# A change to a kernel

A Trainium2 kernel in raw Bass. Each change is traced through the code before it is run; then its result is given, and at the end why.

## The inputs

The reference program's inputs, by name, type and shape:

~~~text
L0_attn_a_x: float32 [8, 256, 128]
L0_attn_a_Mq: float32 [128, 512]
L0_attn_a_Mk: float32 [128, 512]
L0_attn_a_Mv: float32 [128, 128]
L0_attn_b_wq: float32 [128, 128]
L0_attn_b_w_down: float32 [128, 64]
L0_attn_b_wk_up: float32 [64, 128]
L0_attn_b_wv_up: float32 [64, 128]
L0_attn_b_wo: float32 [128, 128]
L0_ffn_w_gate: float32 [128, 8]
L0_ffn_b_gate: float32 [8]
L0_ffn_W1: float32 [8, 128, 512]
L0_ffn_b1: float32 [8, 512]
L0_ffn_W2: float32 [8, 512, 128]
L0_ffn_b2: float32 [8, 128]
~~~

## The kernel

This version passes the check below. Parts that the changes do not touch are left out, as marked.

~~~python
from contextlib import ExitStack
import numpy as np
import concourse.bass as bass
from concourse import mybir
ALU = mybir.AluOpType
ACT = mybir.ActivationFunctionType
AX = mybir.AxisListType
F32 = mybir.dt.float32
BF16 = mybir.dt.bfloat16
I32 = mybir.dt.int32
U32 = mybir.dt.uint32
P = 128
D = 128
B = 8
T = 256
# ... lines 16 to 28 left out
HB = 16
DB = D // HB
LAT = 64
PAGE = 32
NPG = T // PAGE
SCALE_B = float(1.0 / np.sqrt(np.float32(DB)))
MASKED = -1e30
class Chain:
    def __init__(self, eng, sem):
        self.eng, self.sem, self.base, self.k = eng, sem, 0, 0
    def inc(self, ins):
        ins.then_inc(self.sem, 1)
        self.k += 1
    def wait(self):
        self.eng.wait_ge(self.sem, self.base + self.k)
    def link(self, ins):
        self.inc(ins)
        self.wait()
    def restart(self, base):
        self.base, self.k = base, 0
def build(nc, x_in, Mq_in, Mk_in, Mv_in, wq_in, wdown_in, wkup_in, wvup_in, wo_in,
          wg_in, bg_in, W1_in, b1_in, W2_in, b2_in, cst_in, sel_in, out, xs_dram):
    with ExitStack() as ctx:
        def sb(name, shape, dt=F32):
            return ctx.enter_context(nc.sbuf_tensor(name, shape, dt))
        def sem(name):
            return ctx.enter_context(nc.semaphore(name))
# ... lines 56 to 60 left out
        def const(name):
            a, b = CST[name]
            return cst[:, a:b]
# ... lines 64 to 71 left out
        xb = sb("xb", [D, 2, T])
        QT = sb("QT", [P, 2, HA, P])
# ... lines 74 to 76 left out
        E = sb("E", [P, 4, 2, 2, T])
# ... lines 78 to 88 left out
        zeros = sb("zeros", [P, D])
# ... lines 90 to 113 left out
        xg = sb("xg", [P, 2, D])
        xgT = sb("xgT", [D, 2, P])
        hb = sb("hb", [P, 2, MLP])
# ... lines 117 to 123 stand in the diff
        wkv = sb("wkv", [LAT, 2 * D])
        wo = sb("wo", [D, D])
        latT = sb("latT", [LAT, T])
# ... lines 127 to 129 left out
        qs = sb("qs", [P, 2, 2, HB, 64], BF16)
        ks = sb("ks", [P, 2, 2, HB, 64], BF16)
        vst = sb("vst", [P, 2, 2, D])
# ... lines 133 to 140 stand in the diff
        spare = OT[:, :, :, :, :].rearrange("p h j s i -> p (h j s i)").rearrange("p (k u c) -> p k u c", k=2, u=2)
        att, attT = spare[:, 0, :, :], spare[:, 1, :, :]
        qT = QT[:, :, :, :].rearrange("p a j t -> p (a j t)").bitcast(BF16).rearrange(
            "p (a n t) -> p a n t", a=2, t=T)
        kT = keys[:, :].bitcast(BF16).rearrange("p (a n h t) -> p a n h t", a=2, h=2, t=T)
        Eb = E[:, :, :, :, :].rearrange("p s h c q -> p (s h c q)")[:, 0:2 * 3 * 512].rearrange(
            "p (a k c) -> p a k c", a=2, c=512)
        pb = [ctx.enter_context(nc.psum_tensor(f"bank{i}", [P, 512], F32)) for i in range(4)]
        S4 = ctx.enter_context(nc.psum_tensor("S4", [P, 4, 512], F32))
        S = [S4[:, 0:2, :], S4[:, 2:4, :]]
# ... lines 151 to 171 left out
        for n in range(2):
            ffn.append({k: sem(f"f{n}_{k}") for k in
                        ("logits", "chain", "chain1", "chain2", "exp", "counts", "rank", "totals", "pos", "go",
                         "table", "scat0", "scat1",
                         "in0", "in1", "xt", "xgT", "h", "hb", "ht", "hT", "y", "yo",
                         "out0", "out1", "x")})
# ... lines 178 to 184 stand in the diff
        w_loaded = sem("w_loaded")
        pool_const = sem("pool_const")
# ... lines 187 to 196 stand in the diff
            return n == 3 or (n == 1 and isinstance(c, int) and c >= B - 2)
        def normed(n, c, p):
            if own(n, c):
                return yg[:, 2 * c:2 * c + 2, :]
            return xnb[:, p, :, :]
        def waits(eng, s, value):
            if not isinstance(value, int) or value > 0:
                eng.wait_ge(s, value)
        def live(tile):
            return not isinstance(tile, int) or 0 <= tile < SLOTS
        def there(b):
            return not isinstance(b, int) or 0 <= b < B
        def b_rounds(eng, round_):
# ... lines 210 to 214 left out
            for b in range(5, B + 1):
# ... lines 216 to 219 left out
        def b_parts(eng, chain, p, k):
            def part(i, k):
                m = ((0, 2, 5), (0, 1, 4))[i][k]
                return (qs, ks)[i][:, p, :, :, 8 * m:8 * m + 8].rearrange("p u h d -> p (u h) d")
            def view(t, i):
                return t[:, i, :, :].rearrange("p u (h d) -> p (u h) d", d=DB)
            if k == 0:
                flat = [turn[:, j, :, :, :].rearrange("p i u c -> p (i u c)") for j in range(2)]
                chain.inc(eng.tensor_tensor(rest[:, :, :, :].rearrange("p i u c -> p (i u c)"), flat[0], flat[1], ALU.add))
            for i in range(2):
                if k == 0:
                    chain.inc(eng.tensor_tensor(part(i, 0), view(turn[:, 0, :, :, :], i), view(turn[:, 1, :, :, :], i),
                                                ALU.add))
                elif k == 1:
                    chain.inc(eng.tensor_tensor(part(i, 1), view(rest, i), part(i, 0), ALU.subtract))
                    chain.inc(eng.tensor_tensor(view(rest2, i), view(rest, i), part(i, 0), ALU.subtract))
                else:
                    chain.inc(eng.tensor_tensor(part(i, 2), view(rest2, i), part(i, 1), ALU.subtract))
# ... lines 238 to 253 left out
        def _(sp):
            for g in range(4):
                sp.dma_start(x[:, 4 * g:4 * g + 4, :], x_view[:, 4 * g:4 * g + 4, :]).then_inc(x_loaded[g], 16)
            sp.dma_start(cst[:, :], cst_in).then_inc(loaded, 16)
# ... lines 258 to 264 stand in the diff
            sp.dma_start(wkv[:, D:2 * D], wvup_in).then_inc(b_loaded, 16)
            sp.dma_start(wo[:, :], wo_in).then_inc(b_loaded, 16)
            sp.dma_start(wg[:, :], wg_in).then_inc(w_loaded, 16)
            sp.dma_start(bg[:, :], bg_in.unsqueeze(0).to_broadcast([P, NE])).then_inc(w_loaded, 16)
            sp.dma_start(W1[:, :, :], W1_in.rearrange("e d m -> d e m")).then_inc(w_loaded, 16)
            sp.dma_start(W2[:, :, :, :], W2_in.rearrange("e (c p) d -> p e c d", p=P)).then_inc(w_loaded, 16)
            sp.dma_start(b1[:, :, :], b1_in.unsqueeze(0).to_broadcast([P, NE, MLP])).then_inc(w_loaded, 16)
            sp.dma_start(b2[:, :, :], b2_in.unsqueeze(0).to_broadcast([P, NE, D])).then_inc(w_loaded, 16)
            sp.wait_ge(pool_const, 1)
            sp.dma_start(xs_dram.rearrange("(s p) d -> p s d", p=P),
                         zeros[:, :].unsqueeze(1).to_broadcast([P, ROWS // P, D])).then_inc(slots_zero, 16)
            def ffn_loads(n):
                f = ffn[n]
                sp.wait_ge(f["scat0"], 16 * NT // 2)
                sp.wait_ge(f["scat1"], 16 * NT // 2)
                sp.wait_ge(f["table"], 1)
                def load(s, par):
                    at = sp.value_load(row[0:1, bass.ds(s, 1)], min_val=0, max_val=ROWS - P)
                    waits(sp, f["xt"], s - 1)
                    sp.dma_start(xg[:, par, :], xs_dram[bass.ds(at, P), :]).then_inc(f[f"in{par}"], 16)
                load(0, 0)
                load(1, 1)
                with sp.Fori(1, SLOTS // 2) as k:
# ... lines 288 to 294 stand in the diff
                sp.dma_start(out_view[:, 2 * c:2 * c + 2, :], x[:, 2 * c:2 * c + 2, :]).then_inc(stored, 16)
            sp.wait_ge(stored, 16 * B)
        def evacuate_a(eng, p, i, bank):
            copy = eng.tensor_copy if eng.engine == mybir.EngineType.DVE else eng.copy
# ... lines 299 to 304 left out
            if i == 1:
                src = pb[bank][:, :].rearrange("p (j s i) -> p j s i", j=4, s=4)
                return copy(KH[:, p, :, j0:j0 + 4, :].rearrange("p s j i -> p j s i"), src)
            src = pb[bank][:, 0:HA * 32].rearrange("p (j c d) -> p j c d", j=HA, c=2)
            last = copy(Va[:, p, :, :].rearrange("p c (j d) -> p j c d", d=VA), src)
            return last
        @block.vector
        def _(dve):
# ... lines 313 to 321 left out
            def norm_apply(n, c, p):
                s = norm[n]
                dve.wait_ge(s["rstd"], c + 1)
                if own(n, c):
                    if n == 1:
                        dve.wait_ge(copied, len(copies))
                elif isinstance(c, int) and c < 2:
                    if n > 0:
                        dve.wait_ge(norm[n - 1]["xt"], B)
# ... lines 331 to 336 left out
                for u in range(2):
                    last = dve.tensor_scalar(normed(n, c, p)[:, u, :], x[:, bass.ds(c * 2 + u, 1), :].squeeze(1),
                                             mv[:, p, u, 0:1], rstd[:, p, u:u + 1], ALU.subtract, ALU.mult)
                last.then_inc(s["xn"], 1)
            def route_logits(n, c, p, bank):
# ... lines 342 to 357 left out
                dve.tensor_tensor(pair[:, :], onehot[:, 0, :], onehot[:, 1, :], ALU.add).then_inc(f["counts"], 1)
# ... lines 359 to 393 left out
            def a_step(b, hp, p, lag, nxt):
# ... lines 395 to 416 left out
                if hp == 2:
                    if there(b - 1): dve.wait_ge(a_x, b)
# ... lines 419 to 460 left out
            def ffn_table(n):
                f = ffn[n]
                chain = Chain(dve, f["chain"])
                link = chain.link
# ... lines 465 to 479 left out
                dve.scalar_tensor_tensor(out=row[:, :], in0=const("slots"), scalar=float(P), in1=row_f[:, :],
                                         op0=ALU.mult, op1=ALU.add).then_inc(f["table"], 1)
            def ffn_weights(n):
# ... lines 483 to 485 left out
                dve.wait_ge(f["exp"], 2)
                chain.link(dve.tensor_reduce(route_p[:, 1, :], lexp[:, :, :], AX.X, ALU.add))
                chain.link(dve.reciprocal(route_p[:, 0, :], route_p[:, 1, :]))
            def ffn_tiles(n):
                f = ffn[n]
                dve.wait_ge(f["table"], 1)
                def step(s, par, held):
                    if live(s):
                        e = dve.value_load(expert[0:1, bass.ds(s, 1)], min_val=0, max_val=NE - 1)
                    if live(s + 1):
                        dve.wait_ge(f["xt"], s + 2)
                        waits(dve, f["h"], s)
                        dve.tensor_copy(xgT[:, 1 - par, :], pb[0][:, 0:P]).then_inc(f["xgT"], 1)
                    if live(s):
                        dve.wait_ge(f["h"], s + 1)
                        waits(dve, f["ht"], s - 1)
                        dve.tensor_tensor(hb[:, par, :], S4[:, par, :], b1[:, bass.ds(e, 1), :].squeeze(1), ALU.add
                                          ).then_inc(f["hb"], 1)
                    if live(s - 2):
                        e2 = dve.value_load(expert[0:1, bass.ds(s - 2, 1)], min_val=0, max_val=NE - 1)
                        dve.wait_ge(f["y"], s - 1)
                        if isinstance(s, int):
                            waits(dve, f[f"out{par}"], 16 * ((s - 2) // 2))
                        else:
                            dve.wait_ge(f[f"out{par}"], (s - 2 - par) * 8)
                        dve.tensor_tensor(yo[:, par, :], pb[1 + par][:, 0:D], b2[:, bass.ds(e2, 1), :].squeeze(1),
                                          ALU.add).then_inc(f["yo"], 1)
                slot_steps(dve, step, SLOTS + 1)
            def ffn_add(n, c):
                f = ffn[n]
                dve.wait_ge(gathered[c], 32 * n + 32)
                for t in (2 * c, 2 * c + 1):
                    dve.scalar_tensor_tensor(out=x[:, t, :], in0=yg[:, t, :], scalar=route_p[:, 0, t:t + 1],
                                             in1=x[:, t, :], op0=ALU.mult, op1=ALU.add).then_inc(f["x"], 1)
            dve.wait_ge(ffn[0]["chain1"], 7 * B)
            dve.sem_inc(ffn[0]["exp"], 1)
# ... lines 522 to 524 left out
            def b_turn(b, i, src, done):
                dve.wait_ge(bs["latT"] if i == 0 else bs["v"], b + 1)
                cos = const("cos").rearrange("p (u d) -> p u d", u=2)
                sin = const("sin").rearrange("p (u r) -> p u r", u=2)
                for u in range(2):
                    v = src(u).rearrange("p (h d) -> p h d", d=DB)
                    o = [turn[:, k, i, u, :].rearrange("p (h d) -> p h d", d=DB) for k in range(2)]
                    c = cos[:, u, :].unsqueeze(1).to_broadcast([P, HB, DB])
                    sn = sin[:, u, 0:DB].unsqueeze(1).to_broadcast([P, HB, DB])
# ... lines 534 to 537 left out
            def b_kT(b, p, i):
                dve.wait_ge(bs["tk"], b * 2 + i + 1)
                src = pb[0][0:64, :].bitcast(BF16).rearrange("p (n t) -> p n t", n=4)
                dve.tensor_copy(kT[0:64, p, 4 * i:4 * i + 4, 0, :], src).then_inc(bs["kT"], 1)
            def b_repeat(b, p):
                dve.wait_ge(bs["split"], b + 1)
                waits(dve, bs["tk"], b * 2 - 2)
                for t, hi, mid in ((qs, (0, 1), (2, 3)), (ks, (0, 2), (1, 3))):
                    v = t[:, p, :, :, :].rearrange("p u h c -> p (u h) c")
                    dst = v[:, :, 8 * hi[1]:8 * hi[1] + 32].rearrange("p n (m d) -> p n m d", d=8)[:, :, 0:4:3, :]
                    dve.tensor_copy(dst, v[:, :, 0:8].unsqueeze(2).to_broadcast([P, 2 * HB, 2, 8]))
# ... lines 549 to 556 stand in the diff
                    dve.tensor_reduce(nm[:, 1, h0:h0 + 2], pb[2 + d][:, :].rearrange("p (h k) -> p h k", h=2),
                                      AX.X, ALU.max, negate=True).then_inc(bs["max"], 1)
                dve.wait_ge(bs["s"], (b * 4 + q) * 3 + 3)
                dve.tensor_reduce(nm[:, 0, 4 * q:4 * q + 4], S4[:, 3, :].rearrange("p (h k) -> p h k", h=4),
                                  AX.X, ALU.max, negate=True).then_inc(bs["max"], 1)
            def b_normal(b, u):
                dve.wait_ge(bs["on"], b * 2 + u + 1)
                o = pb[1][:, :].rearrange("p (h r) -> p h r", r=32)
                dve.reciprocal(rsum[:, u, :], o[:, :, DB]).then_inc(bs["rsum"], 1)
                dve.wait_ge(bs["rsum"], b * 2 + u + 1)
                waits(dve, bs["at"], b)
                dve.tensor_tensor(att[:, u, :].rearrange("p (h d) -> p h d", d=DB), o[:, :, 0:DB],
                                  rsum[:, u, :].unsqueeze(2).to_broadcast([P, HB, DB]), ALU.mult
                                  ).then_inc(bs["att"], 1)
# ... lines 571 to 578 left out
            def b_round(b, p):
                n, nn, nnn, l = there(b + 1), there(b + 2), there(b + 3), there(b - 1)
# ... lines 581 to 599 left out
                if n: b_max(b + 1, 0)
                if n: b_max(b + 1, 1)
# ... lines 602 to 605 left out
                if isinstance(b, int) and b == 7:
                    norm_apply(3, 5, 1)
                b_router(b, 1, (7,), router_second)
# ... lines 609 to 615 stand in the diff
                    dve.wait_ge(bs["at"], b)
                    dve.tensor_copy(attT[:, :, :], pb[1][:, 0:T].rearrange("p (u t) -> p u t", u=2)
                                    ).then_inc(bs["attT"], 1)
# ... lines 619 to 621 left out
                if n: b_max(b + 1, 3)
                if nnn: b_turn_k(b + 3)
                if l:
                    dve.wait_ge(bs["y"], b)
                    xs = x[:, bass.ds((b - 1) * 2, 2), :]
                    dve.tensor_tensor(xs, xs, pb[1][:, 0:T].rearrange("p (u c) -> p u c", u=2), ALU.add
# ... lines 628 to 640 left out
            for c in range(B + 1):
                if c < B:
# ... lines 643 to 657 left out
            norm_apply(3, B - 1, 1)
            for h in range(B, B + 2):
                router_first(1, h)
                router_second(1, h)
            dve.wait_ge(ffn[1]["chain1"], 7 * B)
            dve.sem_inc(ffn[1]["exp"], 1)
# ... lines 664 to 669 left out
        def _(act):
            def norm_out(n, c, p, bank):
                s = norm[n]
                act.wait_ge(s["xt"], c + 1)
                if n % 2:
                    dst = xnTb[:, p, :, :]
                elif c < 2:
                    dst = xb[:, c, :].rearrange("p (u t) -> p u t", u=2)
                else:
                    dst = xnT[:, 2 * c:2 * c + 2, :]
                act.copy(dst, bank[:, 0:T].rearrange("p (t c) -> p t c", t=2)).then_inc(s["xnT"], 1)
# ... lines 681 to 685 left out
            def a_step(b, hp, p, lag, nxt):
# ... lines 687 to 703 left out
                if isinstance(b, int) and 4 * b + hp < len(copies):
                    if 4 * b + hp == 0:
                        act.wait_ge(loaded, 64)
                        act.wait_ge(sel_loaded, 16)
                    act.copy(*copies[4 * b + hp]).then_inc(copied, 1)
# ... lines 709 to 720 left out
            def ffn_exp(n):
                f = ffn[n]
                act.wait_ge(f["exp"], 1)
                act.activation(lexp[:, :, :], lsub[:, :, :], ACT.Exp).then_inc(f["exp"], 1)
            def ffn_tiles(n):
                f = ffn[n]
                def step(s, par, held):
                    if live(s - 3):
                        at = act.value_load(row[0:1, bass.ds(s - 3, 1)], min_val=0, max_val=ROWS - P)
                    if live(s - 1):
                        act.wait_ge(f["ht"], s)
                        waits(act, f["y"], s - 2)
# ... lines 733 to 743 left out
            def b_latent(b):
                act.wait_ge(bs["p1"], b + 1)
                waits(act, bs["p2"], b)
                act.copy(latT[:, :], pb[0][0:LAT, T:2 * T]).then_inc(bs["latT"], 1)
            def b_v(b, p):
                act.wait_ge(bs["p2"], b + 1)
                src = pb[0][:, :].rearrange("p (u i h d) -> p u i h d", u=2, i=2, d=DB)
                waits(act, bs["vb"], b - 1)
                act.copy(vst[:, p, :, :].rearrange("p u (h d) -> p u h d", d=DB), src[:, :, 1, :, :]).then_inc(bs["v"], 1)
            def b_qT(b, p, i):
                act.wait_ge(bs["tq"], b * 2 + i + 1)
                src = pb[0][:, :].bitcast(BF16).rearrange("p (n t) -> p n t", n=4)
                act.copy(qT[:, p, 4 * i:4 * i + 4, :], src).then_inc(bs["qT"], 1)
            def b_kT(b, p, i):
                act.wait_ge(bs["tk"], b * 2 + i + 1)
                src = pb[0][64:128, :].bitcast(BF16).rearrange("p (n t) -> p n t", n=4)
                act.copy(kT[64:128, p, 4 * i:4 * i + 4, 1, :], src).then_inc(bs["kTa"], 1)
            def b_exp(b, q):
                act.wait_ge(bs["st"], b * 4 + q + 1)
                waits(act, bs["pv"], b * 4 + q - 1)
                act.activation(Eb[:, q % 2, :, :], S4[:, 0:3, :], ACT.Exp, scale=SCALE_B).then_inc(bs["exp"], 1)
            def b_outT(b, p, q):
                act.wait_ge(bs["pv"], b * 4 + q + 1)
                act.copy(OTb[:, p, q, :], pb[1][:, 0:T]).then_inc(bs["ot"], 1)
            def b_round(b, p):
                n, nnn, c, l = there(b + 1), there(b + 3), there(b), there(b - 1)
# ... lines 770 to 784 left out
                if c: b_outT(b, p, 1)
                if nnn: b_v(b + 3, 1 - p)
                if c: b_outT(b, p, 2)
# ... lines 788 to 796 stand in the diff
                    norm_out(3, h - 1, (h - 1) % 2, pb[2])
            for c in range(B):
                norm_out(2, c, c % 2, pb[2 + c % 2])
# ... lines 800 to 802 left out
            norm_out(3, B - 1, 1, pb[2])
# ... lines 804 to 806 left out
        def _(pool):
            pool.memset(zeros[:, :], 0.0).then_inc(pool_const, 1)
# ... lines 809 to 813 left out
            def inverse_deviation(n, c, p):
                s = norm[n]
                pool.wait_ge(s["mv"], c + 1)
                pool.tensor_tensor(rstd[:, p, :], mv[:, p, :, 1], consts[:, 0, :], ALU.add).then_inc(s["vareps"], 1)
# ... lines 818 to 824 left out
                    place = pos[:, 2 * c + u:2 * c + u + 1] if own(2 * n + 1, c) else posb[:, p, u:u + 1]
                    pool.indirect_dma_start(out=xs_dram, out_offset=bass.IndirectOffsetOnAxis(place, 0),
                                            in_=normed(2 * n + 1, c, p)[:, u, :], in_offset=None).then_inc(f[f"scat{p}"], 16)
# ... lines 828 to 835 stand in the diff
                                   zeros[:, :].unsqueeze(1).to_broadcast([P, 2, P]), ALU.add).then_inc(a_xb, 1)
            def a_values(g, q, p, reuse):
# ... lines 838 to 840 left out
                v = Va[:, p, :, :].unsqueeze(1).to_broadcast([P, 2, 2, HA * VA])
                r = rden[:, q, :].rearrange("p (h c) -> p h c", h=2).unsqueeze(3).to_broadcast([P, 2, 2, HA * VA])
                pool.tensor_tensor(vs[:, q, :, :, :], v, r, ALU.mult).then_inc(a_vs, 1)
            def a_batch(b, p, lag, ahead):
                for hp in range(4):
# ... lines 846 to 852 left out
                    if isinstance(b, int) and 4 * b + hp + 3 < B:
                        inverse_deviation(0, 4 * b + hp + 3, (hp + 3) % 2)
                    a_values(b * 4 + hp, hp, p, lag)
                    if hp == 1 and there(b - 3):
                        scatter(0, b - 3, 1 - p)
                    if hp == 2 and there(b - 1):
# ... lines 859 to 870 left out
            pool.wait_ge(a_scores, 4 * B)
            pool.memset(keys[:, :], 0.0).then_inc(bs["zero"], 1)
            pool.wait_ge(ffn[0]["totals"], 1)
            pool.memset(sofar[:, :], 0.0).then_inc(pool_const, 1)
            def gather(n, c):
                f = ffn[n]
                for t in (2 * c, 2 * c + 1):
                    pool.indirect_dma_start(out=yg[:, t, :], out_offset=None, in_=xs_dram,
# ... lines 879 to 885 left out
            for c in range(B + 1):
                if c < B:
# ... lines 888 to 890 left out
            def b_stage(b, p):
                pool.tensor_tensor(xb[:, p, :].rearrange("p (u t) -> p u t", u=2), xnT[:, bass.ds(b * 2, 2), :],
                                   zeros[:, :].unsqueeze(1).to_broadcast([P, 2, P]), ALU.add).then_inc(bs["xb"], 1)
            def b_split(b, p):
                chain = Chain(pool, bs["chain"])
                chain.restart((b - 1) * 9)
# ... lines 897 to 900 left out
                waits(pool, bs["tk"], b * 2 - 2)
                for k in range(3):
# ... lines 903 to 919 stand in the diff
                waits(pool, bs["pv"], b * 4 - 4)
                z = zeros[:, :].rearrange("p (h d) -> p h d", d=DB)
                for u in range(2):
                    last = pool.tensor_tensor(Vb[:, p, u, :, 0:DB], vst[:, p, u, :].rearrange("p (h d) -> p h d", d=DB), z,
                                              ALU.add)
                last.then_inc(bs["vb"], 1)
            def b_round(b, p):
# ... lines 927 to 929 left out
                if there(b + 1):
                    b_place_v(b + 1, 1 - p)
                if there(b + 2):
# ... lines 933 to 943 stand in the diff
                    inverse_deviation(3, 4, 0)
                    scatter(1, 1, 1)
# ... lines 946 to 953 left out
            pool.wait_ge(norm[2]["xnT"], B)
# ... lines 955 to 960 left out
            for c in range(B):
                gather(1, c)
        @block.tensor
        def _(pe):
            def norm_transpose(n, c, p, bank):
                s = norm[n]
                pe.wait_ge(s["xn"], c + 1)
                if n % 2 == 0 and not (n == 0 and c < 2):
                    waits(pe, s["xnT"], c - (0 if n == 0 else 1))
# ... lines 970 to 977 left out
            def ranks(n, c, bank):
                f = ffn[n]
                pe.wait_ge(f["counts"], c + 1)
                waits(pe, f["chain2"], c * 5)
                pe.matmul(bank[:, 2 * NE:3 * NE], const("ones"), sofar[:, :], start=True, stop=False)
                pe.matmul(bank[:, 2 * NE:3 * NE], const("before"), pair[:, :], start=False, stop=True
                          ).then_inc(f["rank"], 1)
            def totals(n):
                f = ffn[n]
                pe.wait_ge(f["chain2"], 5 * B)
                pe.matmul(pb[3][:, 3 * NE:4 * NE], const("ones"), sofar[:, :], start=True, stop=True
# ... lines 989 to 992 left out
            def a_project(b, p, i, free):
# ... lines 994 to 998 left out
                for bank in range(2 if i < 2 else 1):
# ... lines 1000 to 1003 left out
                    dst = pb[bank]
# ... lines 1005 to 1036 left out
            def a_step(b, hp, p, lag, nxt):
# ... lines 1038 to 1057 left out
                if hp == 2 and lag:
                    if there(b - 3):
                        pe.wait_ge(ffn[0]["pos"], b - 2)
                    if isinstance(b, int) and b == 1:
                        pe.wait_ge(norm[0]["xnT"], B)
# ... lines 1063 to 1100 left out
            def ffn_tiles(n):
                f = ffn[n]
                pe.wait_ge(f["table"], 1)
                def step(s, par, held):
# ... lines 1105 to 1109 left out
                    if live(s + 1):
# ... lines 1111 to 1114 left out
                        waits(pe, f["xgT"], s + 1)
                        pe.transpose(pb[0][:, 0:P], xg[:, 1 - par, :], ident).then_inc(f["xt"], 1)
                    if live(s):
                        pe.wait_ge(f["xgT"], s + 1)
                        waits(pe, f["hb"], s - 1)
                        pe.matmul(S4[:, par, :], xgT[:, par, :], W1[:, bass.ds(e, 1), :].squeeze(1), start=True, stop=True
                                  ).then_inc(f["h"], 1)
                    if live(s - 1):
                        pe.wait_ge(f["hb"], s)
                        waits(pe, f["hT"], s - 2)
                        for c in range(MC):
                            last = pe.transpose(S4[:, 3 - par, c * P:(c + 1) * P],
                                                hb[:, 1 - par, c * P:(c + 1) * P], ident)
                        last.then_inc(f["ht"], 1)
                    if live(s - 2):
                        pe.wait_ge(f["hT"], s - 1)
                        waits(pe, f["yo"], s - 3)
# ... lines 1132 to 1138 left out
            def b_q(b, p):
# ... lines 1140 to 1145 left out
                pe.matmul(pb[0][0:LAT, T:2 * T], wdown[:, :], xb[:, p, :], start=True, stop=True).then_inc(bs["p1"], 1)
# ... lines 1147 to 1153 left out
            def b_transpose(src, p, i, done):
                dst = pb[0][:, :].bitcast(BF16)
                for n in range(4):
                    for u in range(2):
                        last = pe.transpose(dst[:, n * T + u * P:n * T + (u + 1) * P],
                                            src[:, p, u, 2 * (4 * i + n):2 * (4 * i + n) + 2, :]
                                            .rearrange("p h c -> p (h c)"), identb[:, :])
                last.then_inc(done, 1)
            def b_tq(b, p, i):
                if i == 0:
                    pe.wait_ge(bs["rep"], b + 1)
                b_transpose(qs, p, i, bs["tq"])
            def b_tk(b, p, i):
                pe.wait_ge(bs["qT"], b * 2 + i + 1)
                b_transpose(ks, p, i, bs["tk"])
            def b_scores(b, p, q):
# ... lines 1170 to 1175 stand in the diff
                    waits(pe, bs["max"], before + d)
                    pe.matmul(pb[2 + d][:, :], qT[:, p, n, P:T], kT[:, p, n, :, :], start=True, stop=True
                              ).then_inc(bs["s"], 1)
                waits(pe, bs["max"], before + 2)
                for d in range(2):
                    n = 2 * q + d
                    last = pe.matmul(S4[:, 3, d * T:(d + 1) * T], qT[:, p, n, 0:P], kT[:, p, n, :, 0:P],
                                     start=True, stop=True)
                last.then_inc(bs["s"], 1)
            def kT_there(b, i):
# ... lines 1186 to 1204 stand in the diff
                pe.wait_ge(bs["exp"], b * 4 + q + 1)
                for h in range(4):
                    pe.matmul(pb[1][32 * h:32 * h + 32, 0:T], Vb[:, p, 0, 4 * q + h, :],
                              Eb[:, q % 2, h // 2, (h % 2) * T:(h % 2 + 1) * T], start=True, stop=False)
                for h in range(4):
                    last = pe.matmul(pb[1][32 * h:32 * h + 32, P:T], Vb[:, p, 1, 4 * q + h, :],
                                     Eb[:, q % 2, 2, h * P:(h + 1) * P], start=False, stop=True)
                last.then_inc(bs["pv"], 1)
            def b_natural(b, p, u):
                if u == 0:
                    pe.wait_ge(bs["ot"], b * 4 + 4)
                for q in range(4):
                    last = pe.transpose(pb[1][:, q * P:(q + 1) * P], OTb[:, p, q, u * P:(u + 1) * P], ident)
                last.then_inc(bs["on"], 1)
            def b_round(b, p):
                n, nn, nnn, c, l = there(b + 1), there(b + 2), there(b + 3), there(b), there(b - 1)
# ... lines 1221 to 1228 left out
                if l:
                    waits(pe, bs["x"], b - 1)
# ... lines 1231 to 1239 left out
                if n and router_at(b, 0) is not None:
                    pe.wait_ge(norm[3]["xnT"], router_at(b, 0))
                    waits(pe, ffn[1]["pos"], router_at(b, 0) - 1)
                if n:
                    b_scores(b + 1, 1 - p, 0)
                    b_tq(b + 1, 1 - p, 1)
                if c: b_scoresT(b, p, 1)
                if n: b_scores(b + 1, 1 - p, 1)
                if c:
                    waits(pe, bs["att"], b * 2 - 1)
                    b_values(b, p, 0)
                if n: b_tk(b + 1, 1 - p, 1)
                if l:
                    if c: pe.wait_ge(bs["ot"], b * 4 + 1)
                    else: pe.wait_ge(bs["att"], b * 2 - 1)
                    b_natural(b - 1, 1 - p, 1)
# ... lines 1256 to 1262 stand in the diff
                    else: pe.wait_ge(bs["ot"], b * 4 + 1)
                    b_values(b, p, 1)
                if l:
                    pe.wait_ge(bs["att"], b * 2)
                    if c: pe.wait_ge(bs["ot"], b * 4 + 2)
                    for u in range(2):
                        last = pe.transpose(pb[1][:, u * P:(u + 1) * P], att[:, u, :], ident)
                    last.then_inc(bs["at"], 1)
                b_router(b, 2, (7,), router_second)
                if n: b_scores(b + 1, 1 - p, 3)
                if nnn: b_kv(b + 3)
                if l and c: pe.wait_ge(bs["attT"], b)
                if c:
                    pe.wait_ge(bs["ot"], b * 4 + 2)
                    b_values(b, p, 2)
                    b_scoresT(b, p, 3)
                    pe.wait_ge(bs["ot"], b * 4 + 3)
                b_router(b, 3, (7,), router_first)
                b_router(b, 0, (8,), router_first)
                if l:
                    if not c: pe.wait_ge(bs["attT"], b)
# ... lines 1284 to 1301 stand in the diff
                    waits(pe, ffn[1]["pos"], h - 2)
                    logits(1, h - 2, h % 2, pb[3])
                if there(h - 1):
                    waits(pe, norm[3]["xnT"], h - 1)
                    norm_transpose(3, h - 1, (h - 1) % 2, pb[2])
            def router_second(h):
                if there(h - 2):
                    ranks(1, h - 2, pb[3])
            def b_router(b, point, rounds, what):
# ... lines 1311 to 1317 stand in the diff
                norm_transpose(2, c, c % 2, pb[2 + c % 2])
                if c == 0: b_q(0, 0)
                if c == 1: b_kv(0)
# ... lines 1321 to 1327 left out
            for h in range(B, B + 2):
# ... lines 1329 to 1332 left out
def _constants():
    i = np.arange(P)
    cols = {}
    cols["ident"] = np.eye(P)
    cols["pick"] = np.concatenate([np.eye(P) * ((i // VA) % 2 == jj)[:, None] for jj in range(2)], 1)
    inv = 1.0 / 10000.0 ** (np.arange(0, DB, 2, dtype=np.float32) / DB)
# ... lines 1339 to 1350 stand in the diff
    cols["steps"] = np.tile(P * np.arange(NT), (P, 1))
    cols["slots"] = np.tile(np.arange(SLOTS), (P, 1))
    cols["ones"] = np.ones((P, P))
# ... lines 1354 to 1363 stand in the diff
    NCST += _c.shape[1]
_INS = ["L0_attn_a_x", "L0_attn_a_Mq", "L0_attn_a_Mk", "L0_attn_a_Mv", "L0_attn_b_wq", "L0_attn_b_w_down",
        "L0_attn_b_wk_up", "L0_attn_b_wv_up", "L0_attn_b_wo", "L0_ffn_w_gate", "L0_ffn_b_gate", "L0_ffn_W1",
        "L0_ffn_b1", "L0_ffn_W2", "L0_ffn_b2"]
def kernel(**inputs):
# ... lines 1369 to 1371 left out
    arrays = {f"in_{n}": np.ascontiguousarray(inputs[n]) for n in _INS}
    arrays["in_constants"] = np.concatenate(list(_constants().values()), 1).astype(np.float32)
# ... lines 1374 to 1376 left out
    out = nc.dram_tensor("out_0", (B, T, D), F32, kind="ExternalOutput").ap()
# ... lines 1378 to 1381 left out
~~~

## The check

Each version is built for the chip and then run in the instruction-level simulator with its race detector on. The run must end, and the outputs must be finite and agree with the reference within bounds. A version can fail by a data race, a semaphore race, a deadlock, NaN or inf, wrong values, a read of memory that it has not written, or a refusal by the build. The simulator fills memory that was never written with NaN and refuses most reads of bytes that still belong to an earlier tile. The race detector takes semaphore waits and drains, with what follows from them, as order. Queue order serves between TensorE's matmuls and transposes, except in the row-tile case below; on another engine it does not order a compute instruction's write after an earlier compute instruction's read, whatever the distance. It also counts as data races, when nothing orders them, two engines on one PSUM bank and 32-partition quadrant, reads included; two matmuls from different row tiles of one tiling mode into one bank and quadrant; and two Pool instructions in which different Q7 cores both read or both write the same 16 partitions, the cores being counted from each operand's start partition. A wait on an engine's compute instruction covers its earlier compute instructions. Most reads of SBUF or PSUM bytes last written under another tensor's name are refused, padding included.

## Change 1, to the kernel above

~~~diff
--- before.py
+++ after.py
@@ -117,7 +117,7 @@
         hT = sb("hT", [P, 2, MC, P])
         yo = sb("yo", [P, 2, D])
         yg = sb("yg", [P, NT, D])
-        sel = sb("sel", [P, HB, P], BF16)
+        masks = sb("masks", [P, 64])
         identb = sb("identb", [P, P], BF16)
         wq = sb("wq", [D, HB * DB])
         wdown = sb("wdown", [D, LAT])
@@ -133,8 +133,8 @@
         Vb = sb("Vb", [P, 2, 2, HB, 32])
         nm = sb("nm", [P, 2, HB])
         nmr = sb("nmr", [P, 2, HB])
-        ms = sb("ms", [P, 2, P], BF16)
-        mT = sb("mT", [P, 2, P], BF16)
+        ms = sb("ms", [P, 2, 2, 24], BF16)
+        mT = sb("mT", [24, 2, T], BF16)
         rsum = sb("rsum", [P, 2, HB])
         OTb = vs[:, :, :, :, :].rearrange("p s h c n -> p (s h c n)").rearrange(
             "p (a q t) -> p a q t", a=2, t=T)
@@ -178,7 +178,7 @@
         gathered = [sem(f"gathered{c}") for c in range(B)]
         bs = {k: sem(f"b_{k}") for k in
               ("const", "chain0", "zero", "xb", "p1", "latT", "turnq", "p2", "turnk", "v", "vb", "chain", "split", "rep", "tq", "qT", "tk",
-               "kT", "kTa", "s", "max", "mchain", "ms", "mt", "mT", "st", "exp", "pv", "ot", "on", "rsum", "att",
+               "kT", "kTa", "s", "max", "mchain", "ms", "mt", "mT", "mrow0", "mrow1", "st", "exp", "pv", "ot", "on", "rsum", "att",
                "at", "attT", "y", "x")}
         b_loaded = sem("b_loaded")
         sel_loaded = sem("sel_loaded")
@@ -187,10 +187,10 @@
         copied = sem("copied")
         slots_zero = sem("slots_zero")
         block = ctx.enter_context(nc.Block())
-        copies = [(sel[:, 4 * k:4 * k + 4, :], yg[:, 4 * k:4 * k + 4, :]) for k in range(4)]
-        for t, name in ((qs, "qmask"), (ks, "kmask")):
+        copies = []
+        for i, t in enumerate((qs, ks)):
             for u in range(2):
-                mask = const(name)[:, 16 * u:16 * u + 16].unsqueeze(1).unsqueeze(1).to_broadcast([P, 2, HB, 16])
+                mask = masks[:, 32 * i + 16 * u:32 * i + 16 * u + 16].unsqueeze(1).unsqueeze(1).to_broadcast([P, 2, HB, 16])
                 copies.append((t[:, :, u, :, 48:64], mask))
         copies.append((identb[:, :], ident))
         def own(n, c):
@@ -258,7 +258,7 @@
             sp.dma_start(Mq[:, :], Mq_in).then_inc(loaded, 16)
             sp.dma_start(Mk[:, :], Mk_in).then_inc(loaded, 16)
             sp.dma_start(Mv[:, :], Mv_in).then_inc(loaded, 16)
-            sp.dma_start(yg[:, :, :], sel_in.rearrange("p (h k) -> p h k", h=HB)).then_inc(sel_loaded, 16)
+            sp.dma_start(masks[:, :], sel_in).then_inc(sel_loaded, 16)
             sp.dma_start(wq[:, :], wq_in).then_inc(b_loaded, 16)
             sp.dma_start(wdown[:, :], wdown_in).then_inc(b_loaded, 16)
             sp.dma_start(wkv[:, 0:D], wkup_in).then_inc(b_loaded, 16)
@@ -288,7 +288,18 @@
                     load(k * 2, 0)
                     load(k * 2 + 1, 1)
                 load(SLOTS - 1, 0)
+            def b_maxima_rows():
+                for b in range(B):
+                    for i in range(2):
+                        sp.wait_ge(bs["mT"], b * 2 + i + 1)
+                        for h in range(2):
+                            for k in range(3):
+                                r = 64 * h + 56 + k
+                                j = (h * 3 + k) * 4
+                                sp.dma_start(qT[r:r + 1, b % 2, 4 * i:4 * i + 4, :], mT[j:j + 4, i, :]
+                                             ).then_inc(bs[f"mrow{i}"], 16)
             ffn_loads(0)
+            b_maxima_rows()
             ffn_loads(1)
             for c in range(B):
                 sp.wait_ge(ffn[1]["x"], 2 * c + 2)
@@ -549,8 +560,8 @@
                     last = dve.tensor_copy(v[:, :, 8 * mid[1]:8 * mid[1] + 8], v[:, :, 8 * mid[0]:8 * mid[0] + 8])
                 last.then_inc(bs["rep"], 1)
             def b_max(b, q):
-                if q == 0:
-                    waits(dve, bs["ms"], b)
+                if q % 2 == 0:
+                    waits(dve, bs["ms"], 2 * b - 1 + q // 2)
                 for d in range(2):
                     h0 = 4 * q + 2 * d
                     dve.wait_ge(bs["s"], (b * 4 + q) * 3 + d + 1)
@@ -609,7 +620,11 @@
                 if isinstance(b, int) and b == 8:
                     norm_apply(3, 6, 0)
                 b_router(b, 2, (7,), router_first)
-                if n: b_max(b + 1, 2)
+                if n:
+                    dve.wait_ge(bs["mt"], b * 2 + 3)
+                    waits(dve, bs["mrow0"], (b + 1) * 96)
+                    dve.tensor_copy(mT[:, 0, :], pb[2][0:24, 0:P].bitcast(BF16)).then_inc(bs["mT"], 1)
+                    b_max(b + 1, 2)
                 if nn: b_repeat(b + 2, p)
                 if nnn: b_turn_q(b + 3)
                 if l:
@@ -788,9 +803,9 @@
                 if c: b_exp(b, 3)
                 b_router(b, 3)
                 if n:
-                    act.wait_ge(bs["mt"], b + 2)
-                    act.copy(mT[:, :, :], pb[2][:, 0:P].bitcast(BF16).rearrange("p (u t) -> p u t", u=2)
-                             ).then_inc(bs["mT"], 1)
+                    act.wait_ge(bs["mt"], b * 2 + 4)
+                    waits(act, bs["mrow1"], (b + 1) * 96)
+                    act.copy(mT[:, 1, :], pb[2][0:24, 0:P].bitcast(BF16)).then_inc(bs["mT"], 1)
             def b_router(b, point):
                 h = router_at(b, point)
                 if h is not None:
@@ -828,8 +843,7 @@
             for c in range(3):
                 inverse_deviation(0, c, c % 2)
             pool.memset(Vb[:, :, :, :, :], 0.0).then_inc(bs["const"], 1)
-            pool.memset(ms[:, :, :], 0.0).then_inc(bs["const"], 1)
-            pool.wait_ge(bs["const"], 2)
+            pool.wait_ge(bs["const"], 1)
             pool.memset(Vb[:, :, :, :, DB:DB + 1], 1.0).then_inc(bs["const"], 1)
             def a_stage(b, p):
                 pool.tensor_tensor(xb[:, p, :].rearrange("p (u t) -> p u t", u=2), xnT[:, bass.ds(b * 2, 2), :],
@@ -903,17 +917,19 @@
                     b_parts(pool, chain, p, k)
                 assert chain.k == 9
                 pool.sem_inc(bs["split"], 1)
-            def b_maxima(b):
+            def b_maxima(b, i):
                 chain = Chain(pool, bs["mchain"])
-                chain.restart(b * 4)
-                pool.wait_ge(bs["max"], b * 12 + 12)
-                waits(pool, bs["mt"], b)
-                parts = ms[:, :, 0:3 * HB].rearrange("p u (h k) -> p u h k", k=3)
-                chain.link(pool.tensor_tensor(
-                    parts[:, :, :, 0], nm[:, :, :], zeros[:, 0:2 * HB].rearrange("p (u h) -> p u h", u=2), ALU.add))
-                chain.inc(pool.tensor_tensor(nmr[:, :, :], nm[:, :, :], parts[:, :, :, 0], ALU.subtract))
-                chain.link(pool.tensor_tensor(parts[:, :, :, 1], nm[:, :, :], parts[:, :, :, 0], ALU.subtract))
-                chain.link(pool.tensor_tensor(parts[:, :, :, 2], nmr[:, :, :], parts[:, :, :, 1], ALU.subtract))
+                chain.restart((b * 2 + i) * 4)
+                pool.wait_ge(bs["max"], b * 12 + 6 * i + 6)
+                waits(pool, bs["mt"], b * 2 + i - 1)
+                def half(t):
+                    return t[:, :, 8 * i:8 * i + 8].rearrange("p u (n h) -> p u n h", h=2)
+                parts = ms[:, i, :, :].rearrange("p u (h k n) -> p u n h k", h=2, k=3)
+                chain.link(pool.tensor_tensor(parts[:, :, :, :, 0], half(nm), zeros[:, 0:16].rearrange(
+                    "p (u n h) -> p u n h", u=2, h=2), ALU.add))
+                chain.inc(pool.tensor_tensor(half(nmr), half(nm), parts[:, :, :, :, 0], ALU.subtract))
+                chain.link(pool.tensor_tensor(parts[:, :, :, :, 1], half(nm), parts[:, :, :, :, 0], ALU.subtract))
+                chain.link(pool.tensor_tensor(parts[:, :, :, :, 2], half(nmr), parts[:, :, :, :, 1], ALU.subtract))
                 pool.sem_inc(bs["ms"], 1)
             def b_place_v(b, p):
                 pool.wait_ge(bs["v"], b + 1)
@@ -933,11 +949,13 @@
                     b_split(b + 2, p)
                 if isinstance(b, int) and b in (5, 6):
                     inverse_deviation(3, b - 3, (b - 3) % 2)
+                if there(b + 1):
+                    b_maxima(b + 1, 0)
                 if there(b + 4):
                     pool.wait_ge(bs["latT"], b + 3)
                     b_stage(b + 4, p)
                 if there(b + 1):
-                    b_maxima(b + 1)
+                    b_maxima(b + 1, 1)
                 if isinstance(b, int) and b == 6:
                     scatter(1, 0, 0)
                 if isinstance(b, int) and b == 7:
@@ -1170,6 +1188,8 @@
                 if q % 2 == 0:
                     pe.wait_ge(bs["qT"], b * 2 + 1 + q // 2)
                     kT_there(b, q // 2)
+                if q % 2 == 0:
+                    waits(pe, bs["mT"], b * 2 + q // 2)
                 before = (b * 4 + q) * 3 - 2
                 for d in range(2):
                     n = 2 * q + d
@@ -1186,19 +1206,21 @@
                 pe.wait_ge(bs["kT"], b * 2 + i + 1)
                 pe.wait_ge(bs["kTa"], b * 2 + i + 1)
             def b_scoresT(b, p, q):
-                if q == 0:
-                    pe.wait_ge(bs["mT"], b + 1)
+                if q % 2 == 0:
+                    pe.wait_ge(bs[f"mrow{q // 2}"], (b + 1) * 96)
                 waits(pe, bs["exp"], b * 4 + q)
                 for d in range(2):
                     for h in range(2):
-                        n, hh = 2 * q + d, 4 * q + 2 * d + h
-                        dst = S4[:, d, h * T:(h + 1) * T]
-                        pe.matmul(dst, kT[:, p, n, h, 0:P], qT[:, p, n, :], start=True, stop=False)
-                        pe.matmul(dst, sel[:, hh, :], mT[:, :, :], start=False, stop=True)
-                        dst = S4[:, 2, (2 * d + h) * P:(2 * d + h + 1) * P]
-                        pe.matmul(dst, kT[:, p, n, h, P:T], qT[:, p, n, P:T], start=True, stop=False)
-                        last = pe.matmul(dst, sel[:, hh, :], mT[:, 1, :], start=False, stop=True)
+                        n = 2 * q + d
+                        pe.matmul(S4[:, d, h * T:(h + 1) * T], kT[:, p, n, h, 0:P], qT[:, p, n, :], start=True, stop=True)
+                        last = pe.matmul(S4[:, 2, (2 * d + h) * P:(2 * d + h + 1) * P], kT[:, p, n, h, P:T],
+                                         qT[:, p, n, P:T], start=True, stop=True)
                 last.then_inc(bs["st"], 1)
+            def b_mt(b, i):
+                pe.wait_ge(bs["ms"], b * 2 + i + 1)
+                for u in range(2):
+                    last = pe.transpose(pb[2][0:24, 0:P].bitcast(BF16)[:, u * P:(u + 1) * P], ms[:, i, u, :], identb[:, :])
+                last.then_inc(bs["mt"], 1)
             def b_values(b, p, q):
                 if q == 0:
                     pe.wait_ge(bs["vb"], b + 1)
@@ -1256,7 +1278,9 @@
                 b_router(b, 1, (7,), router_second)
                 if c: b_scoresT(b, p, 2)
                 b_router(b, 2, (7,), router_first)
-                if n: b_scores(b + 1, 1 - p, 2)
+                if n:
+                    b_mt(b + 1, 0)
+                    b_scores(b + 1, 1 - p, 2)
                 if nnn: b_q(b + 3, 1 - p)
                 if c:
                     if l: pe.wait_ge(bs["att"], b * 2)
@@ -1284,18 +1308,14 @@
                     for u in range(2):
                         last = pe.matmul(pb[1][:, u * D:(u + 1) * D], attT[:, u, :], wo[:, :], start=True, stop=True)
                     last.then_inc(bs["y"], 1)
-                if n:
-                    pe.wait_ge(bs["ms"], b + 2)
-                    for u in range(2):
-                        last = pe.transpose(pb[2][:, 0:P].bitcast(BF16)[:, u * P:(u + 1) * P], ms[:, u, :], identb[:, :])
-                    last.then_inc(bs["mt"], 1)
+                if n: b_mt(b + 1, 1)
                 b_router(b, 3, (7,), router_second)
                 b_router(b, 0, (8,), router_second)
             def router_first(h):
                 if h in (1, 2):
                     pe.wait_ge(bs["max"], 12 * (h + 5))
                 if h in (1, 2, 3):
-                    pe.wait_ge(bs["mT"], h + 5)
+                    pe.wait_ge(bs["mT"], 2 * (h + 5))
                 if h == 2:
                     pe.wait_ge(pool_const, 6)
                 if there(h - 2):
@@ -1311,7 +1331,7 @@
                 if isinstance(b, int) and b in rounds:
                     what(router_at(b, point))
             pe.wait_ge(b_loaded, 80)
-            pe.wait_ge(bs["const"], 3)
+            pe.wait_ge(bs["const"], 2)
             pe.wait_ge(copied, len(copies))
             pe.wait_ge(bs["zero"], 1)
             for c in range(B):
@@ -1339,12 +1359,7 @@
     ang = np.outer(np.arange(T, dtype=np.float32), inv)
     cos, sin = np.repeat(np.cos(ang), 2, 1), np.repeat(np.sin(ang), 2, 1)
     sin[:, 0::2] *= -1
-    page = np.arange(T)[:, None] // PAGE
-    pages = np.arange(NPG)[None, :]
-    zero = np.zeros((T, 8))
-    qmask = np.concatenate([np.where(page < pages, MASKED, 0.0), zero], 1)
-    kmask = np.concatenate([page == pages, zero], 1)
-    for name, c in (("cos", cos), ("sin", sin), ("qmask", qmask), ("kmask", kmask)):
+    for name, c in (("cos", cos), ("sin", sin)):
         cols[name] = np.concatenate([c[:P], c[P:]], 1)
     cols["order"] = np.tile(NE - np.arange(NE), (P, 1))
     cols["region"] = np.tile(REGION * np.arange(NE), (P, 1))
@@ -1354,10 +1369,13 @@
     cols["before"] = np.triu(np.ones((P, P)), 1)
     return cols
 def _select():
-    s = np.zeros((P, HB, P), np.float32)
-    for h in range(HB):
-        s[3 * h:3 * h + 3, h, :] = 1.0
-    return s.reshape(P, HB * P)
+    page = np.arange(T)[:, None] // PAGE
+    pages = np.arange(NPG)[None, :]
+    zero = np.zeros((T, 8))
+    qmask = np.concatenate([np.where(page < pages, MASKED, 0.0), zero], 1)
+    kmask = np.concatenate([page == pages, zero], 1)
+    kmask[:, NPG:NPG + 3] = 1.0
+    return np.concatenate([m for c in (qmask, kmask) for m in (c[:P], c[P:])], 1).astype(np.float32)
 CST, NCST = {}, 0
 for _name, _c in _constants().items():
     CST[_name] = (NCST, NCST + _c.shape[1])
~~~

### Trace

1. The hunks, in order.
- `sel` (4096 B per partition) becomes `masks` [P,64] F32.
- `ms` becomes [P,2,2,24], `mT` [24,2,T]; semaphores `mrow0`, `mrow1` appear.
- `copies` shrinks from 9 to 5; the SP load targets `masks`, not `yg`.
- SP gains `b_maxima_rows`: 6 DMAs per (b, i) from `mT` into `qT`.
- DVE `b_max` waits `ms` per half; DVE copies `mT[:, 0, :]`, ACT `mT[:, 1, :]`, both out of `pb[2]`.
- Pool loses the memset of `ms`; `b_maxima` runs per half.
- PE `b_scores` gains an `mT` wait; `b_scoresT` drops the `sel` matmuls and waits `mrow`; `b_mt` is new.
- `router_first` and `const` counts change; host `_select` now yields masks.

2. Host layout. qmask and kmask are each [256,16]; `_select` concatenates q u0, q u1, k u0, k u1 into [128,64]. `copies` reads `32 * i + 16 * u`, which matches. `kmask[:, NPG:NPG + 3] = 1.0` sets columns 8..10, that is columns 56..58 of each 64-wide head; the q columns there are 0. The DRAM declaration of `sel_in` is left out. `masks` is written by SP before ACT copies it behind `sel_loaded` 16; `loaded` 64 covers cst, Mq, Mk, Mv for `identb`. With 5 copies the indices are 4b+hp = 0..4. The copies no longer stage through `yg`.

3. Index check of the row route. `parts` views `(h k n)`, so a part sits at h*12 + k*4 + n. SP uses `j = (h * 3 + k) * 4` and takes j..j+3, n = 0..3. `half` splits 8 heads as (n h), so the head is 8i+2n+h. In `b_transpose` pair 4i+n puts head h at rows 64h..64h+63, so row `64 * h + 56 + k` of `qT[.., 4i+n, :]` belongs to exactly that head. First: j=0, row 56; last: h=1,k=2, j=20, row 122. All 24 columns of `ms` are written, so the lost memset leaves no unwritten byte.

4. Values. `b_scores` must see zeros in rows 56..58, `b_scoresT` the three bf16 parts of the negated maximum times 1.0. The other head's half of kT is zero from the `keys` memset, as `b_kT` fills rows 0:64 for h=0 and 64:128 for h=1. The products then equal the old `sel` matmul sum. Each S4 region is now one start/stop matmul, so nothing accumulates across the bank's cleared bits.

5. Can the row DMA land before `b_scores` has read the zeros? For (b,0): `b_maxima` waits `max` 12b+6, six increments from q=0,1, each after its `s`. Then `ms` 2b+1, PE transposes, `mt` 2b+1, DVE copies, `mT` 2b+1, SP issues. For (b,1): `max` 12b+12, `ms` 2b+2, `mt` 2b+2, ACT, `mT` 2b+2. The reads of that half are finished. The rows' previous writer, ACT's `b_qT`, is upstream through `qT`.

6. Can `b_scoresT` read before the rows arrive? It waits `mrow{q // 2}` at (b+1)*96 for q=0 and 2; 6 DMAs of 16 make 96. At b=0: 96; at b=3: 384; at b=7: 768. The Trainium skill's DMA page says only the full count proves landing and that in-flight DMAs sharing a semaphore can fill a partial count. Here the total of all issued is waited, and batch b+1's DMAs follow a copy that itself waited (b+1)*96. No other increments can meet it.

7. Rewriting `qT`. Batch b+2 reuses parity b%2. ACT's `b_qT` waits `tq`, issued by PE after the round that held `b_scoresT` of batch b, hence after the `mrow` waits. The overwrite is ordered behind both the DMA and the reads.

8. `mT` has two incrementers. Could ACT's count meet the wait meant for DVE? `b_scores(b,2)` waits 2b+1, after `b_scores(b,0)` waited 2b; `b_mt(b,1)` comes later on PE, so ACT's increment 2b+2 follows DVE's. Batch b+1 begins behind the wait for 2b+2 in `b_scores(b+1,0)`. Ordered.

9. Bank `pb[2]`. `b_mt(b+1,0)` writes it after `max` covered DVE's reads of q=0,1; `b_scores(b+1,2)` overwrites it after `mT` 2(b+1)+1. `b_mt(b+1,1)` follows `max` for q=2,3, and the next `b_scores` q=0 waits 2(b+2). In rounds 5 and 6 the router's users precede `b_scores(b+1,0)` with its `xnT` wait; in round 7 `n` is false. `router_first` waits 12, 14, 16 for h=1,2,3, both halves of batches 5, 6, 7. The transpose output [24,128] bf16 has even unit-step runs aligned to 4 bytes, the case the PSUM page calls right.

10. `ms`, `nm`, `nmr` reuse. `b_max` waits 2b-1 for half 0 and 2b for half 1, the prior batch's counts. `b_maxima` waits `mt` 2b+i-1, the prior transpose of that half. The chain restarts at 4(2b+i) with 4 increments, each dependent read behind a `link`. Operands stay in SBUF with three free dims, starting at partition 0.

11. Deadlock. The loop DVE → Pool → PE → DVE inside a round: DVE has done `b_max(b+1,1)` before waiting `mt` 2b+3; Pool reaches `b_maxima(b+1,0)` after `b_split(b+2)`, whose turned K came in DVE round b-1. In rounds 5 and 6 `inverse_deviation(3, b - 3, ..)` also stands before it and waits `mv`. If the DVE statistics for that chunk came later in the round than the `mt` wait, a cycle would close. Those lines are left out; but x of chunk b-3 is finished in round b-2, and `norm_apply(3, 5, 1)` in round 7 follows x of chunk 5 by one round, which fits statistics done earlier. SP reaches the rows after `ffn_loads(0)` and leaves before the second FFN's loads are needed.

12. DMA operands. The destination is one partition with [4,256], the source 4 partitions of 256: 1024 elements each, partition only in dim 0, last dim contiguous. The shapes differ by a unit dim; the Trainium skill does not say whether that is refused. `const` counts are now 1 then 2, matching the PE wait. Space shrinks.

13. Weighing. Every new count and hand-over checked closes. Riskiest is the DMA into live `qT` rows, closed by `pe.wait_ge(bs[f"mrow{q // 2}"], (b + 1) * 96)` and the `max`–`ms`–`mt`–`mT` chain. What remains is the left-out statistics placement and the unit dim. The forecast is a pass.

Verdict before the run: it passes the check (chance of passing: 76 in 100).

### Result

The version passed the check. It also gave the right result on a Trainium2 chip.

## Why change 1 passed

A near version failed with a semaphore race:

~~~text
SemaphoreRace: PE (I-7175) waits for semaphore $236 b_mrow >= 96, which can be met by SP (I-172) (incremented it to 16), SP (I-173) (incremented it to 32), SP (I-174) (incremented it to 48), SP (I-175) (incremented it to 64), SP (I-176) (incremented it to 80), SP (I-177) (incremented it to 96) and also by SP (I-176) (incremented it to 80), SP (I-177) (incremented it to 96), SP (I-179) (incremented it to 112), SP (I-180) (incremented it to 128), SP (I-181) (incremented it to 144), SP (I-182) (incremented it to 160): on hardware the wait may pass after either.
~~~

From that version to this one:

~~~diff
--- before.py
+++ after.py
@@ -179,5 +179,5 @@
         bs = {k: sem(f"b_{k}") for k in
               ("const", "chain0", "zero", "xb", "p1", "latT", "turnq", "p2", "turnk", "v", "vb", "chain", "split", "rep", "tq", "qT", "tk",
-               "kT", "kTa", "s", "max", "mchain", "ms", "mt", "mT", "mrow", "st", "exp", "pv", "ot", "on", "rsum", "att",
+               "kT", "kTa", "s", "max", "mchain", "ms", "mt", "mT", "mrow0", "mrow1", "st", "exp", "pv", "ot", "on", "rsum", "att",
                "at", "attT", "y", "x")}
         b_loaded = sem("b_loaded")
@@ -298,5 +298,5 @@
                                 j = (h * 3 + k) * 4
                                 sp.dma_start(qT[r:r + 1, b % 2, 4 * i:4 * i + 4, :], mT[j:j + 4, i, :]
-                                             ).then_inc(bs["mrow"], 16)
+                                             ).then_inc(bs[f"mrow{i}"], 16)
             ffn_loads(0)
             b_maxima_rows()
@@ -623,5 +623,5 @@
                 if n:
                     dve.wait_ge(bs["mt"], b * 2 + 3)
-                    waits(dve, bs["mrow"], (b * 2 + 1) * 96)
+                    waits(dve, bs["mrow0"], (b + 1) * 96)
                     dve.tensor_copy(mT[:, 0, :], pb[2][0:24, 0:P].bitcast(BF16)).then_inc(bs["mT"], 1)
                     b_max(b + 1, 2)
@@ -805,5 +805,5 @@
                 if n:
                     act.wait_ge(bs["mt"], b * 2 + 4)
-                    waits(act, bs["mrow"], (b * 2 + 2) * 96)
+                    waits(act, bs["mrow1"], (b + 1) * 96)
                     act.copy(mT[:, 1, :], pb[2][0:24, 0:P].bitcast(BF16)).then_inc(bs["mT"], 1)
             def b_router(b, point):
@@ -1208,5 +1208,5 @@
             def b_scoresT(b, p, q):
                 if q % 2 == 0:
-                    pe.wait_ge(bs["mrow"], (b * 2 + q // 2 + 1) * 96)
+                    pe.wait_ge(bs[f"mrow{q // 2}"], (b + 1) * 96)
                 waits(pe, bs["exp"], b * 4 + q)
                 for d in range(2):
~~~

The place most easily broken is the count on the row DMAs. Each (b, i) issues six `sp.dma_start(qT[r:r + 1, ...` of 16, so 96 per half-batch. PE must not run `b_scoresT` until all six have landed, and the copies into `mT` must not overwrite rows still being read.

The line that keeps it right is `).then_inc(bs[f"mrow{i}"], 16)`, with the wait `bs[f"mrow{q // 2}"], (b + 1) * 96`. On one semaphore per half, the next six DMAs are issued only after `mT` for b+1, and the copy that raises it has waited `(b + 1) * 96`. So every later increment comes after the increments that the wait counted.

The near version put both halves on `mrow`. Half 1 goes into other columns of `mT`, and its copy waited `(b * 2 + 2) * 96`, which at b+1 = 0 is 0 (b = -1). Its six DMAs could therefore be in flight beside half 0's. The message shows this: the wait for 96 is met by I-172 to I-177, or by a set including I-179 to I-182. The rule is in the message and on the skill's DMA page: in-flight DMAs sharing a semaphore can fill each other's count.

The trace in hindsight. The forecast was right. Step 6 decided it: 96 per half, one semaphore per half, and the next batch's DMAs behind a copy that waited `(b+1)*96`. Its counts 96, 384 and 768 recount correctly.

Step 2 holds in "`loaded` 64 covers cst, Mq, Mk, Mv for `identb`": the four loads add 16 each, and the wait stands under `4 * b + hp == 0`, before the first copy, so it precedes `identb` too.

Step 11 rested on left-out lines for where the statistics stand, and step 12 left the unit dim between [1,4,256] and [4,256] open. The pass settles both for the build and simulator, and the right result on the chip agrees. Step 7 leaned on the left-out order of PE's round.

To carry over. When several DMAs count on one semaphore and a wait asks for part of the total while the rest may be in flight, check that each later increment is ordered after that wait or after the increments that it counted; two groups in flight together need a semaphore each, unless every wait made while they may be in flight counts both.
